# A change to a kernel

A Trainium2 kernel in raw Bass. Each change is traced through the code before it is run; then its result is given, and at the end why.

## The inputs

From the reference program:

~~~python
kernel_name = 'mk_hybrid_d1_jaxref_r8_3c020f'
~~~

The reference program's inputs, by name, type and shape:

~~~text
L0_attn_a_hidden_states: float32 [4, 512, 128]
L0_attn_a_rms1_w: float32 [128]
L0_attn_a_rms2_w: float32 [128]
L0_attn_a_in_proj_w: float32 [128, 512]
L0_attn_a_conv_w: float32 [256, 1, 4]
L0_attn_a_conv_b: float32 [256]
L0_attn_a_x_proj_w: float32 [256, 96]
L0_attn_a_dt_proj_w: float32 [64, 256]
L0_attn_a_dt_proj_b: float32 [256]
L0_attn_a_A_log: float32 [256, 16]
L0_attn_a_D_skip: float32 [256]
L0_attn_a_out_proj_w: float32 [256, 128]
L0_attn_a_router_w: float32 [128, 8]
L0_attn_a_Wg: float32 [8, 128, 512]
L0_attn_a_Wu: float32 [8, 128, 512]
L0_attn_a_Wd: float32 [8, 512, 128]
L0_attn_b_W_dq: float32 [64, 128]
L0_attn_b_W_uq: float32 [128, 64]
L0_attn_b_W_dkv: float32 [64, 128]
L0_attn_b_W_uk: float32 [128, 64]
L0_attn_b_W_uv: float32 [128, 64]
L0_attn_b_W_o: float32 [128, 128]
L0_ffn_w_gate: int32 [384, 128]
L0_ffn_w_up: int32 [384, 128]
L0_ffn_w_down: int32 [128, 384]
~~~

## The kernel

This version passes the check below. Parts that the changes do not touch are left out, as marked.

~~~python
from contextlib import ExitStack
import concourse.bass as bass
from concourse import mybir
F32 = mybir.dt.float32
BF16 = mybir.dt.bfloat16
F32R = mybir.dt.float32r
I32 = mybir.dt.int32
U32 = mybir.dt.uint32
ALU = mybir.AluOpType
ACT = mybir.ActivationFunctionType
AX = mybir.AxisListType.X
P = 128
EPS = 1e-5
NEG = -1.0e38
class Chain:
    def __init__(self, eng, sem):
        self.eng, self.sem, self.n = eng, sem, 0
# ... lines 18 to 21 left out
def build(nc, x_in, rms1_w, rms2_w, in_proj_w, conv_w, conv_b, x_proj_w, dt_proj_w, dt_proj_b,
          A_log, D_skip, out_proj_w, router_w, Wg, Wu, Wd, W_dq, W_uq, W_dkv, W_uk, W_uv, W_o,
          w_gate, w_up, w_down, out):
    NB, L, D = x_in.shape
    NT = NB * L // P
    TB = L // P
    DI = in_proj_w.shape[1] // 2
    CT = DI // P
    NS = A_log.shape[1]
    DC = conv_w.shape[2]
    RK = dt_proj_w.shape[0]
    NE, _, FF = Wg.shape
    FT = FF // P
    HID = w_gate.shape[0]
    HT = HID // P
    QL, KVL = W_dq.shape[0], W_dkv.shape[0]
    NH, HS = 16, D // 16
    HG = 4
    HB = 2
    HL = HB * L
    QS = float(HS) ** -0.5
    DQ = 1.0 / 127.0
    assert HT == 3 and FF == L and D == P and L == 512 and CT == 2 and FT == 4 and NH == HG * 4
    xd = x_in.rearrange("b (j p) d -> b p j d", p=P)
    od = out.rearrange("b (j p) d -> b p j d", p=P)
    ctx = ExitStack()
    with ctx:
        def sb(name, shape, dt=F32):
            return ctx.enter_context(nc.sbuf_tensor(name, shape, dt))
        def sem(name):
            return ctx.enter_context(nc.semaphore(name))
        ps = ctx.enter_context(nc.psum_tensor("ps", [P, 8, 512], F32))
        def bank(k, n=1):
            return ps[:, k, :] if n == 1 else ps[:, k:k + n, :]
        x = sb("x", [P, NT, D])
        with nc.sbuf_tensor("r_rounded", [P, NB, L], F32R) as r_rounded:
            pass
        r = sb("r", [P, NT, D])
        NROW = D + 2
        nbr = sb("nb", [P, 2, TB, NROW])
        nb = nbr[:, :, :, 0:D]
        with nc.sbuf_tensor("xT_rounded", [P, 2, L], F32R) as xT_rounded:
            pass
        xT = sb("xT", [P, 2, L])
        stats = sb("stats", [P, NT, 6])
        mv = sb("mv", [P, NT, 2])
        small = sb("small", [P, 4, NT])
        ident = sb("ident", [P, P])
        cmask = sb("cmask", [P, L])
        identb = sb("identb", [P, P], BF16)
        kmask = sb("kmask", [P, P], BF16)
        neghalf = sb("neghalf", [P, NT])
        wgT = sb("wgT", [P, HID], F32R)
        wuT = sb("wuT", [P, HID], F32R)
        wdT = sb("wdT", [P, HT, D])
        mT = sb("mT", [P, D])
        vx = sb("vx", [P, D])
        w1c = sb("w1c", [P, 1])
        w2c = sb("w2c", [P, 1])
        rw = sb("rw", [P, NE])
        wtok = sb("wtok", [P, NT, NE + 2])
        iota8 = sb("iota8", [P, NE])
        wqq = sb("wqq", [P, D])
        m8 = sb("m8", [P, NT])
        LATE = 16 * L
        SPARE = 32
        HIDDEN_AT = 32 * 1024 - SPARE
        LATE_AT = HIDDEN_AT + 2 * HT * L
        ARENA = LATE_AT + LATE
        H2T_AT, XE_AT = 4112, LATE_AT + 13 * L
        with (nc.sbuf_tensor("below_h2T", [P, H2T_AT], F32),
              nc.sbuf_tensor("h2T_rounded", [P, NB, L], F32R) as h2T_rounded,
              nc.sbuf_tensor("below_hidden", [P, HIDDEN_AT - H2T_AT - NB * L], F32),
              nc.sbuf_tensor("hidden_rounded", [P, NB, L], F32R) as hidden_rounded,
              nc.sbuf_tensor("below_xE", [P, XE_AT - HIDDEN_AT - NB * L], F32),
              nc.sbuf_tensor("xE_rounded", [P, L], F32R) as xE_rounded):
            pass
        arena = sb("arena", [P, ARENA])
        at = [0]
        def carve(shape, dt=F32):
            n = 1
            for s in shape:
                n *= s
            words = n if dt != BF16 else n // 2
            a = arena[:, at[0]:at[0] + words]
            at[0] += words
            assert at[0] <= ARENA, at[0]
            if dt != F32:
                a = a.bitcast(dt)
            names = " ".join(f"a{i}" for i in range(len(shape)))
            if len(shape) == 1:
                return a
            return a.rearrange(f"p ({names}) -> p {names}", **{f"a{i}": s for i, s in enumerate(shape)})
# ... lines 115 to 220 left out
        SL = 3
# ... lines 222 to 228 left out
        qq = carve([SL, NH // 2, L], BF16)
# ... lines 230 to 238 left out
        kz = carve([SL, 2, NH // 2, L], BF16)
# ... lines 240 to 251 left out
        pts = (pt[:, 0], pt[:, 1], r[:, :, :].rearrange("p (g k) d -> p g (k d)", g=4))
# ... lines 253 to 278 left out
        def kslot(b):
            return (SL - 1 - b) % SL
# ... lines 281 to 309 left out
        s_ones = [sem(f"ones_placed{b}") for b in range(SL)]
# ... lines 311 to 356 left out
        s_ws = sem("block_weights_copied")
        s_dn = sem("down_done")
        s_yb = sem("block_output_ready")
        s_yst = [sem(f"block_output_stored{k}") for k in range(YR)]
        s_nb2 = sem("second_token_numbers")
        s_ga = [sem(f"outputs_gathered{b}") for b in range(NB)]
        s_cb = sem("expert_outputs_added")
        s_dst = sem("block_targets_ready")
        s_xr = sem("residual_added")
        s_fn = sem("ffn_normalised")
        s_ft = sem("ffn_transposed")
        s_fxT = sem("ffn_xT_ready")
        s_fxl = sem("ffn_xT_low_part_ready")
        s_fg = sem("ffn_gate_done")
        s_fu = sem("ffn_up_done")
        s_fs = sem("ffn_silu_done")
        s_fh = sem("ffn_hidden_ready")
        s_fd = sem("ffn_down_done")
        s_fa = sem("ffn_added")
        s_an = sem("attn_normalised")
        s_at = sem("attn_transposed")
        s_axT = sem("attn_xT_ready")
        s_aq = sem("attn_qk_done")
        s_av = sem("attn_v_done")
        s_qh = sem("first_part_ready")
        s_qr = sem("rest_ready")
        s_qp = sem("parts_ready")
        s_qk = [[sem(f"{w}_rows_placed{b}") for w in "qk"] for b in range(NB)]
        s_qz = [sem(f"q_zeros_placed{b}") for b in range(NB)]
        s_vv = sem("v_ready")
        s_s1 = sem("scores_q_major")
        s_mx = sem("row_max_ready")
        s_m3 = sem("max_parts_ready")
        s_mt = sem("max_transposed")
        s_mr = sem("max_rows_ready")
        s_mp = [sem(f"max_rows_placed{q}") for q in range(2)]
        s_s2 = sem("scores_k_major")
        s_ex = sem("exp_done")
        s_pv = sem("pv_done")
        s_ot = sem("o_copied")
        s_ott = sem("o_transposed")
        s_yn = sem("attn_divided")
        s_ya = sem("attn_added")
        block = ctx.enter_context(nc.Block())
        def wait(eng, s, n):
            if not isinstance(n, int) or n > 0:
                eng.wait_ge(s, n)
        def tiles(b):
            return slice(TB * b, TB * b + TB)
        max_rows = bank(7).bitcast(BF16)[0:6 * (NH // 4), 0:L]
        def ffn_input(p, b):
            high = ((xT_rounded[:, 0, :], xT_rounded[:, 1, :], xE_rounded[:, :], xT_rounded[:, 0, :])[b] if p
                    else h2T_rounded[:, b, :])
            return high, (hidden_rounded if p else r_rounded)[:, b, :]
        def hidden(p, b):
            return pt[:, b % 2, 0:HT, :] if p else fhh[:, b % 2, :, :]
        def o_bank(b, qt):
            return 6 if b == NB - 1 and qt % 2 else 7
        def half_of(i):
            return (0, i) if i < FIRST else (1, i - FIRST)
        def rows_of(h, a, b):
            if h == 0:
                return xg0[:, a:b, :]
            return xg1[:, a:b, :] if b <= CH[1][-2] else xg2[:, a - CH[1][-2]:b - CH[1][-2], :]
        def puts_before(i):
            return len([n for n in range(i) if n % YR == i % YR])
        def block_row(i):
            return yb1[:, i, :] if i < FIRST else yb[:, i % YR, :]
        def expert_of(eng, i):
            h, k = half_of(i)
            if h and k < NE:
                return slice(k, k + 1)
            if k == (NE if h else 0):
                eng.wait_ge(s_eb, h + 1)
            n = k - NE if h else k
            return bass.ds(eng.value_load(ebt[0:1, h, n:n + 1], min_val=0, max_val=NE - 1), 1)
        def tiles_of(h):
            return slice(2 * TB * h, 2 * TB * h + 2 * TB)
        DT = (2, 4, 4, 4)
        X_BANK = (4, 0, 4, 4)
        OUT_BANK = (4, 5, 6, 7)
        def state_of(b, n):
            return b * NS + n
        POOL_LAG, SUM_LAG = 2, 2
# ... lines 441 to 499 left out
                 (turn(P), ao[:, :], ident[:], True, aoT[:, :], 0),
                 (turn(P), adq[0:QL, :], auqT[0:QL, :], False, wqq[:], n0 + 1),
                 (turn(P), auqT[0:QL, :], adq[0:QL, :], False, aqqT[:, :], n0 + 1),
                 (turn(KVL), auv[:, 0:KVL], aoT[:, :], False, av[0:KVL, :], n0 + 2),
                 (turn(KVL), auk[:, 0:KVL], aqqT[:, :], False, akT[0:KVL, :], n0 + 4),
                 (turn(P), adkv[0:KVL, :], akT[0:KVL, :], False, mT[:], n0 + 6),
                 (turn(P), adkv[0:KVL, :], av[0:KVL, :], False, vx[:], n0 + 5)]
        NPREP = len(prep)
        PREP_AT = [2, 4, 6, 52, 54, 56]
        first_1 = NS * HB
        AHEAD = {3: ("xi", 0, 0), 5: ("xi", 0, 1), 7: ("xi", 1, 0), 8: ("xi", 1, 1), 9: ("taps", 0, 0), 10: ("taps", 0, 1),
                 11: ("z", 0, 0), 12: ("taps1", 0, 0), 13: ("taps1", 0, 1), 14: ("z", 0, 1), 15: ("taps", 1, 0),
                 16: ("taps", 1, 1), 18: ("taps1", 1, 0), 19: ("taps1", 1, 1), 22: ("x_proj", 0, 0), 24: ("dt_proj", 0, 0),
                 28: ("x_proj", 1, 0), 30: ("dt_proj", 1, 0), first_1 + 2: ("out_proj", 0, 0), 58: ("z", 1, 0), 61: ("z", 1, 1)}
        COPY_AT = {(5, 1): ("xi", 0, 0), (7, 1): ("xi", 0, 1), (9, 1): ("xi", 1, 0), (10, 1): ("xi", 1, 1),
                   (12, 1): ("conv", 0, 0), (13, 1): ("z", 0, 0), (15, 1): ("conv", 0, 1), (16, 1): ("z", 0, 1),
                   (21, 1): ("silu", 0, 0), (24, 1): ("rows", 0, 0), (26, 0): ("abs", 0, 0), (26, 1): ("relu", 0, 0),
                   (27, 0): ("abs", 0, 1), (27, 1): ("relu", 0, 1), (28, 0): ("exp", 0, 0), (29, 0): ("log", 0, 0),
                   (30, 1): ("rows", 1, 0), (32, 0): ("abs", 1, 0), (32, 1): ("relu", 1, 0), (33, 0): ("abs", 1, 1),
                   (33, 1): ("relu", 1, 1), (34, 0): ("exp", 1, 0), (35, 0): ("log", 1, 0),
                   (36, 0): ("squares", 0, 0), (36, 1): ("squares", 1, 0), (38, 0): ("norm", 0, 0), (38, 1): ("norm", 1, 0),
                   (40, 1): ("input", 0, 0), (41, 0): ("input", 1, 0),
                   (60, 1): ("z", 1, 0)}
        SILU_AT = 21
        XI_BANK, Z_BANK = ((5, 5), (5, 4)), ((4, 4), (4, 4))
        DELTA_AT = {4: 1, 30: 2, 36: 3}
        RESIDUAL_AT = first_1 + 3
        ROUTE_AT = {"power": first_1 + 6, "h2turn": first_1 + 7, "router": first_1 + 9,
                    "top": first_1 + 11, "rank": first_1 + 12, "fill": first_1 + 13, "slots": first_1 + 15}
        TOKENS_AT = first_1 + 1
        SCATTER_FROM = first_1 + 16
        turns = (((0, 0, 0), (0, 2, P)), ((1, 0, 0), (1, 2, P)), ((0, 1, 0), (1, 1, 2 * P)), ((0, 3, 0),), ((1, 3, 0),))
        TURNS = len(turns)
        PAIRS, UNITS, LAG = NH // 2, (NH // 4) * TB, 2
        HP = PAIRS // 2
        uses = {"qk": "qk_rest", "o_turn": "o_add", "f_turn": "f_low"}
        PATTERN = (("maxima", 0, "use", "maxima", 1, "values", "maxima", "short"),
                   (0, "use", "maxima", 1, "maxima", "short"))
        ramp = {(1, 1): [("combine", 2), ("f_norm", 0, 2)], (2, 0): [("f_normalise", 0, 2), ("f_turn", 0, 2)],
                (2, 1): [("f_low", 0, 2), ("combine", 3), ("f_norm", 0, 3)], (3, 0): [("tile", 2, 0), ("f_normalise", 0, 3)],
                (3, 1): [("tile", 2, 1), ("f_turn", 0, 3)], (4, 0): [("f_low", 0, 3), ("tile", 2, 2)], (4, 1): [("tile", 3, 0), ("f_down", 2)],
                (5, 0): [("tile", 3, 1), ("f_add", 2)], (5, 1): [("tile", 3, 2), ("f_down", 3), ("f_add", 3)]}
        steps, later, use = [("f_down", 1), ("f_add", 1)], [], []
        for a in range(NB * PAIRS + HP + LAG):
            b, j = divmod(a, PAIRS)
            for n in range(1, NB):
                if a == max(0, PAIRS * n - 10):
                    later += [("norm", n), None, ("normalise", n), ("turn", n), ("qk", n, 0), ("qk", n, 1), ("vals", n)]
            turn_n = 0
            for i in range(2):
                c = 2 * (a - HP - LAG) + i
                unit = 0 <= c < NB * UNITS
                for part in PATTERN[i]:
                    if part == "maxima":
                        if b < NB:
                            steps.append(("maxima", b, j, turn_n))
                        turn_n += 1
                    elif part in (0, 1):
                        if unit:
                            steps.append(("scores", c, part))
                    elif part == "values":
                        if 2 <= c <= NB * UNITS:
                            steps += [("values", c - 2), ("values", c - 1)]
                            if c % UNITS == 0:
                                o = c // UNITS - 1
                                later = [("o_turn", o, qt) for qt in range(TB)] + later
                                if o < NB - 1:
                                    later += [("f_norm", 1, o), ("f_normalise", 1, o), ("f_turn", 1, o)]
                    elif part == "use":
                        steps += use
                        use = []
                    elif later:
                        short = later.pop(0)
                        if short:
                            steps.append(short)
                            if short[0] in uses:
                                use = [(uses[short[0]],) + short[1:]]
                steps += ramp.get((a, i), [])
            if b < NB and j % HP == HP - 1:
                steps.append(("split_max", b, j // HP))
                later = [None, ("place_max", b, j // HP)] + later
        for c in range(NB * UNITS - 2, NB * UNITS):
            steps.append(("values", c))
        steps += use
        last = NB - 1
        in_moe = {0: [("h2norm",), ("h2turn", 0)], 1: [("h2turn", 1), ("carry",)], 2: [("route",), ("top",)],
                  3: [("rank",), ("slots",)], 5: [("targets", 0), ("shift",)], 7: [("exps",)], 9: [("weights",)],
                  10: [("add_r", 0)], 11: [("add_r", 1)], 12: [("add_r", 2)], 13: [("add_r", 3)], 18: [("targets", 1)],
                  27: [("combine", 0), ("f_norm", 0, 0)], 28: [("f_normalise", 0, 0)], 29: [("f_turn", 0, 0), ("f_low", 0, 0)],
                  30: [("combine", 1), ("f_norm", 0, 1)], 31: [("f_normalise", 0, 1)], 32: [("f_turn", 0, 1), ("f_low", 0, 1)],
                  33: [("f_down", 0)], 34: [("f_add", 0), ("norm", 0)], 35: [("normalise", 0)], 36: [("turn", 0)],
                  37: [("qk", 0, 0)], 38: [("qk_rest", 0, 0), ("qk", 0, 1)], 39: [("qk_rest", 0, 1), ("vals", 0)]}
        tile_after = {30: (0, 0), 31: (0, 1), 32: (0, 2), 34: (1, 0), 35: (1, 1), 36: (1, 2)}
        items = []
        for i in range(NBLK):
            items.append(("block", i))
            if i in tile_after:
                items.append(("tile",) + tile_after[i])
        NITEM = len(items)
        left = [part for short in later if short
                for part in ([short, ("f_low",) + short[1:]] if short[0] == "f_turn" else [short])]
        before = [("o_turn", last, 0), ("o_turn", last, 1)] + left
        in_ffn = {(0, 0): [("o_add", last, 0), ("o_turn", last, 2), ("o_add", last, 1)],
                   (0, 1): [("o_turn", last, 3), ("o_add", last, 2)], (0, 2): [("o_add", last, 3), ("f_norm", 1, 3)],
                  (1, 0): [("f_normalise", 1, 3)], (1, 1): [("f_turn", 1, 3), ("f_low", 1, 3)]}
        last_ffn = before + [event for events in in_ffn.values() for event in events]
        def item(*what):
            return items.index(what)
        def tile_number(p, b, f):
            return (p * NB + b - 2) * HT + f
        assert PREPS[-1].stop == NPREP
        def attend(parts, events):
            for name, *args in events:
                if name in parts:
                    parts[name](*args)
        @block.sync
        def _(sp):
            for b in range(NB):
                sp.dma_start(x[:, tiles(b), :], xd[b]).then_inc(s_x[b], 16)
            sp.wait_ge(s_w, 16 * len(loads))
            for dst, src in (
                (wint[:, 0, :].rearrange("p (t d) -> p t d", t=HT), w_gate.rearrange("(t p) d -> p t d", p=P)),
                (wint[:, 1, :].rearrange("p (t d) -> p t d", t=HT), w_up.rearrange("(t p) d -> p t d", p=P)),
                (wint[:, 2, :], w_down),
                (adq[0:QL, :], W_dq), (auq[:, 0:QL], W_uq), (adkv[0:KVL, :], W_dkv),
                (auk[:, 0:KVL], W_uk), (auv[:, 0:KVL], W_uv), (ao[:, :], W_o),
            ):
                sp.dma_start(dst, src).then_inc(s_aw, 16)
            sp.dma_start(wde[:, :, :].rearrange("p e (t d) -> p e t d", t=FT),
                         Wd.rearrange("e (t p) d -> p e t d", p=P)).then_inc(s_wg, 16)
            sp.wait_ge(s_zr, 1)
            all_rows = moe_rows.rearrange("(p q) d -> p q d", p=P)
            for q in (0, BLANK):
                w = min(BLANK, NBLK - q)
# ... lines 634 to 694 left out
            def place_ones(b):
                sp.wait_ge(s_rows, 1)
                sp.wait_ge(s_kz, b + 1)
                for r in range(2):
                    sp.dma_start(kz[64 * r + QR:64 * r + QR + 24:8, kslot(b), r, :, :],
                                 onesr[0:3, :].unsqueeze(1).to_broadcast([3, PAIRS, L])).then_inc(s_ones[b], 16)
            def place_zeros(b):
                if b == 2:
                    sp.wait_ge(s_fu, tile_number(0, NB - 1, HT - 1) + 1)
                for r in range(2):
                    sp.dma_start(qq[64 * r + QR:64 * r + 64:8, b % SL, :, :],
                                 zeror[0:8, :].unsqueeze(1).to_broadcast([8, PAIRS, L])
                                 ).then_inc(s_qz[b], 16)
            def place(b, w, parts, halves=(0, 1)):
                g = kslot(b) if w else b % SL
                for n, part in enumerate((Q_PARTS, K_PARTS)[w]):
                    if part in parts and w == 0:
                        sp.dma_start(qq[n:P:8, g, :, :], qp[:, w, part, :]).then_inc(s_qk[b][w], 16)
                    elif part in parts:
                        for r in halves:
                            sp.dma_start(kz[64 * r + n:64 * r + 64:8, g, r, :, :],
                                         qp[64 * r:64 * r + 64, w, part, :]).then_inc(s_qk[b][w], 16)
            def place_first(b, w):
                if b >= SL:
                    sp.wait_ge(s_s2, 2 * UNITS * (b - SL + 1))
                if w == 0 and b:
                    if b < SL:
                        place_ones(b)
                    place_zeros(b)
                sp.wait_ge(s_qh, 2 * b + w + 1)
                place(b, w, (0,))
            def place_rest(b, w):
                sp.wait_ge(s_qp, 2 * (2 * b + w) + 2)
                place(b, w, (1, 2), (0,) if (b, w) == (0, 1) else (0, 1))
            place_ones(0)
            place_zeros(0)
            load_outputs(0)
            load_outputs(1)
            parts = dict(qk=place_first, qk_rest=place_rest)
            for i in range(NBLK):
                attend(parts, in_moe.get(i, []))
            load_outputs(2)
            load_outputs(3)
            attend(parts, steps)
            for b in range(NB):
                sp.wait_ge(s_fa, NB + b + 1)
                sp.dma_start(od[b], x[:, tiles(b), :]).then_inc(s_out, 16)
            sp.wait_ge(s_out, 16 * NB)
        @block.gpsimd
        def _(pool):
            G = nc.gpsimd
            ch = Chain(pool, s_pch)
            G.memset(ident[:], 0.0)
            G.memset(cmask[:], 0.0)
            G.memset(kmask[:], 0.0)
            ch.link(G.memset(neghalf[:], -0.5))
            G.affine_select(out=ident[:], in_=ident[:], compare_op=ALU.not_equal, fill=1.0, base=0,
                            pattern=[[-1, P]], channel_multiplier=1).then_inc(s_const, 1)
            G.affine_select(out=cmask[:, L - P:L], in_=cmask[:, L - P:L], compare_op=ALU.is_ge, fill=NEG,
                            base=0, pattern=[[-1, P]], channel_multiplier=1)
            G.affine_select(out=kmask[:], in_=kmask[:], compare_op=ALU.is_ge, fill=NEG,
                            base=0, pattern=[[1, P]], channel_multiplier=-1)
            G.iota(iota8[:], pattern=[[1, NE]], base=0, channel_multiplier=0,
                   allow_small_or_imprecise_dtypes=True)
            G.memset(onesq[:, :], 1.0)
            ch.link(G.memset(tri[:, :], 1.0))
            G.affine_select(out=tri[:, :], in_=tri[:, :], compare_op=ALU.is_gt, fill=0.0, base=0,
                            pattern=[[1, P]], channel_multiplier=-1)
            G.memset(mk[:, TH, :], 0.0)
            G.memset(ones8[:, :], 1.0)
            G.iota(iota_b[:, :], pattern=[[1, SECOND - NE]], base=0, channel_multiplier=0,
                   allow_small_or_imprecise_dtypes=True)
            G.iota(iota_full[:, :], pattern=[[P, NE]], base=P, channel_multiplier=0,
                   allow_small_or_imprecise_dtypes=True)
            G.iota(iota_rest[:, :], pattern=[[-P, NE]], base=(NE - 1) * P, channel_multiplier=0,
                   allow_small_or_imprecise_dtypes=True)
            ch.link(G.iota(iota_carry[:, :], pattern=[[P, NE]], base=FIRST * P, channel_multiplier=0,
                           allow_small_or_imprecise_dtypes=True))
            pool.sem_inc(s_const, 1)
            numbers = nbr.rearrange("p c j d -> p (c j) d")
            G.iota(numbers[:, :, D], pattern=[[2 * P, TH]], base=0, channel_multiplier=2,
                   allow_small_or_imprecise_dtypes=True)
            ch.link(G.memset(blank.rearrange("p q d -> p (q d)"), 0.0))
            G.memset(blank[:, :, D:D + 1], FAR).then_inc(s_zr, 1)
            asked = [0]
            def powers(col, width):
                asked[0] += 1
                pool.wait_ge(s_var, asked[0])
                G.tensor_tensor(small[:, 2, col:col + width], small[:, 1, col:col + width],
                                neghalf[:, col:col + width], ALU.pow).then_inc(s_rstd, 1)
            def two_powers(h):
                asked[0] += 1
                pool.wait_ge(s_var, asked[0])
                sl = tiles_of(h)
                G.tensor_tensor(small[:, 2:4, sl], small[:, 0:2, sl], neghalf[:, sl].unsqueeze(1).to_broadcast([P, 2, 2 * TB]),
                                ALU.pow).then_inc(s_rstd, 1)
            def mean_powers(h):
                asked[0] += 1
                pool.wait_ge(s_var, asked[0])
                sl = tiles_of(h)
                ch.link(G.tensor_scalar(small[:, 1, sl], small[:, 3, sl], 1.0 / D, EPS, ALU.mult, ALU.add))
                G.tensor_tensor(small[:, 2, sl], small[:, 1, sl], neghalf[:, sl], ALU.pow).then_inc(s_rstd, 1)
            for h in range(HB):
                two_powers(h)
# ... lines 799 to 845 left out
            for j in range(NST - SCATTER_FROM, 2 * TH):
                scatter(0, j // 2, j % 2)
            for b in range(HB, NB):
                powers(TB * b, TB)
            pool.wait_ge(s_sc[0], 16 * 2 * TH)
            ch.link(G.iota(numbers[:, :, D], pattern=[[2 * P, TH]], base=2 * NTOK, channel_multiplier=2,
                           allow_small_or_imprecise_dtypes=True))
            G.iota(unused[:, :], pattern=[[1, NBLK]], base=4 * NTOK, channel_multiplier=NBLK,
                   allow_small_or_imprecise_dtypes=True).then_inc(s_nb2, 1)
            def clear_keys(b):
                G.memset(kz[:, kslot(b), :, :, :].rearrange("p r j l -> p (r j l)").bitcast(F32), 0.0).then_inc(s_kz, 1)
            def clear_values(b):
                v1 = vv[:, b].rearrange("p t h w -> p (t h) w")
                ch.link(G.memset(v1, 0.0))
                G.memset(v1[:, :, HS:HS + 1], 1.0).then_inc(s_vpad, 1)
            pool.wait_ge(s_op, NB)
            G.memset(onesr[:, :], 1.0)
            G.memset(zeror[:, :], 0.0).then_inc(s_rows, 1)
            def norm(b):
                powers(TB * b, TB)
            def add_output(b, qt):
                pool.wait_ge(s_yn, b * TB + qt + 1)
                G.tensor_tensor(x[:, TB * b + qt, :], x[:, TB * b + qt, :], yn[:, qt, :], ALU.add).then_inc(s_ya, 1)
            def split_qk(b, w):
                n = 2 * b + w
                pool.wait_ge(s_qr, n + 1)
                if b:
                    pool.wait_ge(s_qk[b - 1][w], 16 * (7, 14)[w])
                G.tensor_copy(qp[:, w, 1, :], qr[:, w, :]).then_inc(s_qp, 1)
                pool.wait_ge(s_qp, 2 * n + 1)
                G.tensor_tensor(qp[:, w, 2, :], qr[:, w, :], qp[:, w, 1, :], ALU.subtract).then_inc(s_qp, 1)
            def split_max(b, q):
                k, n = b % 2, 2 * b + q
                pool.wait_ge(s_mx, (2 * b + q + 1) * HP * TURNS)
                wait(pool, s_mt, n - 3)
                js = slice(HP * q, HP * q + HP)
                src, rest = nm[:, k, :, :, js], nr[:, k, :, :, js]
                first, second, third = (m3[:, k, q, :, :, c, :] for c in range(3))
                ch.link(G.tensor_copy(first, src))
                ch.link(G.tensor_tensor(rest, src, first, ALU.subtract))
                ch.link(G.tensor_copy(second, rest))
                G.tensor_tensor(third, rest, second, ALU.subtract).then_inc(s_m3, 1)
            parts = dict(norm=norm, f_norm=lambda p, b: norm(b), qk_rest=split_qk, split_max=split_max,
                         o_add=add_output)
            for q in range(len(CH[0]) - 1):
                pool.wait_ge(s_xg[0][q], 16)
            pool.wait_ge(s_h2, NB)
            for t in range(TH):
                for k in range(2):
                    scatter(1, t, k)
            for i in range(FIRST):
                put_block(i)
            for i in range(FIRST + 1, NBLK):
                put_block(i - 1)
                if i == FIRST + 2:
                    pool.wait_ge(s_wpc, NPREP)
                    clear_keys(0)
                if FIRST + 4 <= i < FIRST + 4 + NB - 1:
                    if i == FIRST + 6:
                        for k in range(YR):
                            pool.wait_ge(s_yst[k], 16 * (FIRST // YR))
                    clear_values(i - FIRST - 4)
                attend(parts, in_moe.get(i, []))
            put_block(NBLK - 1)
            pool.wait_ge(s_fd, 2)
            clear_values(NB - 1)
            attend(parts, steps + last_ffn)
        @block.scalar
        def _(act):
            S = nc.scalar
            ch = Chain(act, s_ach)
            for dst, src in loads:
                act.dma_start(dst, src).then_inc(s_w, 16)
            S.preload_act_table(ACT.Exp)
            act.wait_ge(s_w, 16 * len(loads))
            S.activation(aneg[:, :, :], aneg[:, :, :], ACT.Exp).then_inc(s_aexp, 1)
            def mamba_input(h, c, k):
                act.wait_ge(s_tr, HB * h + c + 1)
                S.activation(mamba_in(h, c), bank(k), ACT.Copy, scale=w1c[:, 0:1]).then_inc(s_xT, 1)
            for c in range(HB):
                mamba_input(0, c, c)
            def moe_input(b):
                act.wait_ge(s_tr2, b + 1)
                S.activation(h2T[:, b, :], bank((4, 5, 7, 7)[b]), ACT.Copy, scale=w2c[:, 0:1]).then_inc(s_h2T, 1)
            def prep_copies(q):
# ... lines 931 to 1027 left out
            def copy_ahead(what, c, e):
# ... lines 1029 to 1053 left out
                elif what == "norm":
# ... lines 1055 to 1105 left out
            def clear_keys(b):
                S.copy(kz[:, kslot(b), :, :, :].rearrange("p r j l -> p (r j l)").bitcast(F32).rearrange(
# ... lines 1108 to 1122 left out
            def vals(b):
# ... lines 1124 to 1126 left out
            def place_max(b, q):
# ... lines 1128 to 1133 left out
                for r in range(2):
                    act.dma_start(qq[64 * r + QR:64 * r + QR + 24:8, b % SL, HP * q:HP * q + HP, :],
                                  mrow[3 * HP * r:3 * HP * (r + 1), q, :]).then_inc(s_mp[q], 16)
            def exps(c, q):
                kt = c % TB
# ... lines 1139 to 1143 left out
                S.activation(pts[c % 3][:, 2 * q:2 * q + 2, kt * P:L], ps[:, 2 * q:2 * q + 2, kt * P:L],
                             ACT.Exp).then_inc(s_ex, 1)
# ... lines 1146 to 1154 left out
            parts = dict(f_turn=f_turn, turn=turn, qk=first_part, vals=vals, place_max=place_max, scores=exps, values=outputs,
# ... lines 1156 to 1164 left out
            parts["tile"] = ramp_tile
# ... lines 1166 to 1185 left out
            for m, what in enumerate(items):
# ... lines 1187 to 1190 left out
                if what[0] == "block":
# ... lines 1192 to 1195 left out
                    attend(parts, in_moe.get(i, []))
            parts["combine"] = clear_last
# ... lines 1198 to 1200 left out
            for n, part in enumerate(K_PARTS):
                if part:
                    act.dma_start(kz[64 + n:P:8, kslot(0), 1, :, :], qp[64:P, 1, part, :]).then_inc(s_qk[0][1], 16)
            clear_keys(1)
            attend(parts, steps)
            attend(parts, before)
            for b in range(NB):
                for f in range(HT):
                    tile_silu(tile_number(1, b, f))
                    attend(parts, in_ffn.get((b, f), []))
        @block.vector
        def _(dve):
# ... lines 1213 to 1259 left out
            V.tensor_copy(identb[:], ident[:])
# ... lines 1261 to 1297 left out
            def fill_blocks(ranks):
# ... lines 1299 to 1301 left out
                ch.link(V.tensor_tensor(scmp[:, 0:NE, :], tot.unsqueeze(2).to_broadcast([P, NE, NE]),
                                        iota_full[:, :].unsqueeze(1).to_broadcast([P, NE, NE]), ALU.is_ge))
# ... lines 1304 to 1313 left out
            def first_slots(ranks):
# ... lines 1315 to 1318 left out
                ch.link(V.tensor_tensor(past, rho, by_tile(limit[:, :]), ALU.is_ge))
# ... lines 1320 to 1339 left out
            def second_slots(ranks):
# ... lines 1341 to 1345 left out
                V.tensor_tensor(past, rho, by_tile(carry_room[:, :]), ALU.is_ge)
# ... lines 1347 to 1443 left out
            for g in range(NST):
# ... lines 1445 to 1464 left out
                if g == ROUTE_AT["fill"]:
# ... lines 1466 to 1519 left out
            def norm(b):
                dve.wait_ge(s_fa, b + 1)
                layernorm_start(b)
            def f_norm(p, b):
# ... lines 1524 to 1564 left out
            parts = dict(norm=norm, normalise=normalise_block, f_norm=f_norm, f_normalise=f_normalise, f_low=f_low, qk_rest=rest_part,
# ... lines 1566 to 1590 left out
            parts.update(f_add=lambda b: add(0, b), tile=lambda b, f: hid(0, b, f))
            for m, what in enumerate(items):
                dve.wait_ge(s_sg, m + 1)
                dve.wait_ge(s_u2, m + 1)
                if what[0] == "block":
# ... lines 1596 to 1600 left out
                    attend(parts, in_moe.get(i, []))
# ... lines 1602 to 1606 left out
            attend(parts, steps)
            attend(parts, before)
            for b in range(NB):
                for f in range(HT):
# ... lines 1611 to 1613 left out
                    attend(parts, in_ffn.get((b, f), []))
            add(1, NB - 1)
        @block.tensor
        def _(pe):
            T = nc.tensor
            def mm(o, l, rr, start=True, stop=True):
                return T.matmul(o, l, rr, start=start, stop=stop)
# ... lines 1621 to 1628 left out
            def prepare(q):
# ... lines 1630 to 1632 left out
                for o, l, rr, turned, _, _ in prep[PREPS[q]]:
                    (T.transpose(o, l, rr) if turned else mm(o, l, rr)).then_inc(s_wp, 1)
# ... lines 1635 to 1639 left out
            def router(h):
                pe.wait_ge(s_h2T, HB * h + HB)
                for c in range(HB):
                    for j in range(TB):
                        t = c * TB + j
                        last = mm(ps[:, (4, 7)[h], t * NE:t * NE + NE], h2T[:, HB * h + c, j * P:j * P + P], rw[:])
                last.then_inc(s_rt, 1)
            def rank(h):
# ... lines 1648 to 1650 left out
                mm(o, tri[:, :], m, stop=False)
                for t in range(1, TH + 1):
                    last = mm(o[:, t * NE:], onesq[:, :], m[:, 0:(TH + 1 - t) * NE], start=False, stop=(t == TH))
                last.then_inc(s_rk, 1)
            pe.wait_ge(s_w, 16 * len(loads))
            def x_proj(h, c):
                last_bank = X_BANK[HB * h + c]
                for e in range(CT):
                    last = mm(ps[0:RK + 2 * NS, last_bank, :], xpw[:, e, :], xc[:, e, c * L:c * L + L],
                              start=(e == 0), stop=(e == CT - 1))
                last.then_inc(s_pj, 1)
            def dt_proj(h, c):
                pe.wait_ge(s_dts, HB * h + c + 1)
                for e in range(CT):
                    mm(bank(DT[HB * h + c] + e), dtw[0:RK, e * P:e * P + P], dts[0:RK, c, :]).then_inc(s_dtp, 1)
            def out_proj(h, behind=None):
                pe.wait_ge(s_yg, 2 * h + 2)
                for c in range(HB):
                    for j in range(TB):
                        for e in range(CT):
                            last = mm(ps[:, OUT_BANK[HB * h + c], j * P:j * P + P], zs[:, e, c * L + j * P:c * L + j * P + P],
# ... lines 1672 to 1675 left out
            def taps(o, c, some):
                for k in some:
                    last = mm(o, convd[:, k, :], xip[:, c, 0, 1 + k:1 + k + L], start=(k == 0), stop=(k == DC - 1))
                return last
            def inputs_0():
                for c in range(HB):
                    pe.wait_ge(s_xT, c + 1)
                    banks = ((2, 3, 4, 5), (6, 7, 0, 1))[c]
                    for m in range(4):
                        mm(bank(banks[m]), ipw[:, m * P:m * P + P], mamba_in(0, c)).then_inc(s_ip, 1)
# ... lines 1686 to 1699 left out
            def taps_1(o, c, some):
                for k in some:
                    last = mm(o, convd1[:, k, :], xip[:, c, 1, 1 + k:1 + k + L], start=(k == 0), stop=(k == DC - 1))
                return last
            def ahead(what, c, e):
                if what == "xi":
# ... lines 1706 to 1710 left out
                    mm(bank(XI_BANK[c][e]), ipw[:, e * P:e * P + P], mamba_in(1, c)).then_inc(s_ip, 1)
                elif what == "z":
# ... lines 1713 to 1717 left out
                    mm(bank(Z_BANK[c][e]), ipw[:, (2 + e) * P:(3 + e) * P], mamba_in(1, c)).then_inc(s_ip, 1)
# ... lines 1719 to 1741 left out
            def skip(b):
                c = b % HB
                for e in range(CT):
                    mm(bank(e), dskd[:, e, :], xc[:, e, c * L:c * L + L], stop=False)
            def ysum(g):
# ... lines 1747 to 1751 left out
                for e in range(CT):
                    last = mm(bank(e), ident[:], src[:, e, :], start=False, stop=(g % NS == NS - 1))
# ... lines 1754 to 1776 left out
            def sum_turned(g, j):
                pe.wait_ge(s_hs, TB * (turn_count(g) - 1) + j + 1)
                for e in range(CT):
                    last = mm(ps[:, e, j * P:j * P + P], turned_chunk(j)[:, e * P:e * P + P], ident[:],
# ... lines 1781 to 1841 left out
            def gate_up(i):
# ... lines 1843 to 1846 left out
                for f in range(FT):
                    fs = slice(f * P, f * P + P)
                    last = mm(ps[:, m % 2, fs], wst[:, i % 2, 0, fs], xh[:, i % 2, :])
                last.then_inc(s_g, 1)
                wait(pe, s_hm, m - 1)
                for f in range(FT):
                    fs = slice(f * P, f * P + P)
                    last = mm(ps[:, 2 + m % 2, fs], wst[:, i % 2, 1, fs], xh[:, i % 2, :])
                last.then_inc(s_u2, 1)
            def down(i, e):
                pe.wait_ge(s_hm, item("block", i) + 1)
                wait(pe, s_yb, i)
                for f in range(FT):
                    last = mm(ps[:, 6, 0:D], hs[:, i % 2, f * P:f * P + P],
# ... lines 1861 to 1871 left out
                for j in range(TB):
                    last = T.transpose(ps[:, 7, j * P:j * P + P], nb[:, b % 2, j, :], ident[:])
                last.then_inc(s_at, 1)
            def qk(b, w):
                bank7((s_qh, s_qr), (2 * b + w + 1,) * 2)
                pe.wait_ge(s_axT, b + 1)
                mm(bank(7), (wqq, mT)[w][:], xA[:, 0:L]).then_inc(s_aq, 1)
            def vals(b):
                bank7((s_vv,), (b + 1,))
                for j in range(TB):
                    last = mm(ps[:, 7, j * P:j * P + P], xA[:, j * P:j * P + P], vx[:])
                last.then_inc(s_av, 1)
            def maxima(b, j, n):
                if j == n == 0:
                    for w in range(2):
                        pe.wait_ge(s_qk[b][w], 16 * (7, 14)[w])
                    pe.wait_ge(s_qz[b], 32)
                    if b < SL:
                        pe.wait_ge(s_ones[b], 32)
                m = (b * PAIRS + j) * TURNS + n
                wait(pe, s_mx, m - 1)
                for r, qt, col in turns[n]:
                    w = (qt + 1) * P
                    last = mm(ps[:, 4 + m % 2, col:col + w], qq[:, b % SL, j, qt * P:qt * P + P],
                              kz[:, kslot(b), r, j, 0:w])
                last.then_inc(s_s1, 1)
            def place_max(b, q):
                n = 2 * b + q
                pe.wait_ge(s_m3, n + 1)
                bank7((s_mr,), (n + 1,))
                for qt in range(TB):
                    last = T.transpose(max_rows[:, qt * P:qt * P + P],
                                       m3[:, b % 2, q, qt, :, :, :].rearrange("p r c j -> p (r c j)"), identb[:])
                last.then_inc(s_mt, 1)
            def scores(c, q):
                b, u, kt = c // UNITS, c // TB % 4, c % TB
                if c == q == 0:
                    pe.wait_ge(s_fh, tile_number(0, NB - 1, HT - 1) + 1)
                if c % (UNITS // 2) == 0 and q == 0:
                    pe.wait_ge(s_mp[u // 2], 32 * (b + 1))
                wait(pe, s_ex, 2 * (c - 1) + q + 1)
                for r in range(2):
                    mm(ps[:, 2 * q + r, kt * P:L], kz[:, kslot(b), r, 2 * u + q, kt * P:kt * P + P],
                       qq[:, b % SL, 2 * u + q, kt * P:L], stop=False)
                for r in range(2):
                    last = mm(ps[:, 2 * q + r, kt * P:kt * P + P], identb[:], kmask[:], start=False)
                last.then_inc(s_s2, 1)
            def values(c):
                b, u, kt = c // UNITS, c // TB % 4, c % TB
                pe.wait_ge(s_ex, 2 * c + 2)
                if c == 0:
                    pe.wait_ge(s_fa, NB)
                if kt == 0:
                    wait(pe, s_ot, c // TB)
                for g in range(4):
                    last = mm(ps[32 * g:32 * g + 32, 6, kt * P:L], vv[:, b, kt, 4 * u + g, :],
                              pts[c % 3][:, g, kt * P:L], start=(kt == 0), stop=(kt == TB - 1))
                last.then_inc(s_pv, 1)
            def finish(b, qt):
                pe.wait_ge(s_ot, 4 * (b + 1))
                if o_bank(b, qt) == 7:
                    bank7((s_yn,), (b * TB + qt + 1,))
                elif qt > 1:
                    pe.wait_ge(s_yn, b * TB + qt - 1)
                for u in range(4):
                    last = T.transpose(ps[:, o_bank(b, qt), u * P:u * P + P], ot[:, u, qt * P:qt * P + P], ident[:])
                last.then_inc(s_ott, 1)
            def f_turn(p, b):
                pe.wait_ge(s_fn, p * NB + b + 1)
                bank7((s_fxl,), (p * NB + b + 1,))
                for j in range(TB):
                    last = T.transpose(ps[:, 7, j * P:j * P + P], nb[:, b % 2, j, :], ident[:])
                last.then_inc(s_ft, 1)
            parts = dict(f_turn=f_turn, turn=turn, qk=qk, vals=vals, maxima=maxima, place_max=place_max, scores=scores,
                         values=values, o_turn=finish, h2turn=turn_last, route=lambda: router(1), rank=rank_last)
            pe.wait_ge(s_wg, 16 * (2 * NE + 1))
            def two_parts(o, w, f, p, b):
                high, low = ffn_input(p, b)
                mm(o, w[:, f * P:f * P + P], high, stop=False)
                return mm(o, w[:, f * P:f * P + P], low, start=False)
            def moe_tile(b, f):
                m = item("tile", b, f)
                pe.wait_ge(s_fxl, b + 1)
                wait(pe, s_sg, m - 1)
                two_parts(bank(m % 2), wgT, f, 0, b).then_inc(s_g, 1)
                wait(pe, s_hm, m - 1)
                two_parts(bank(2 + m % 2), wuT, f, 0, b).then_inc(s_u2, 1)
            def ffn_tile(p, b, f):
                n = tile_number(p, b, f)
                pe.wait_ge(s_fxl, p * NB + b + 1)
                wait(pe, s_fh, n - 1)
                two_parts(bank(n % 2), wgT, f, p, b).then_inc(s_fg, 1)
                two_parts(bank(2 + n % 2), wuT, f, p, b).then_inc(s_fu, 1)
            def ffn_down(p, b):
# ... lines 1966 to 1976 left out
                for t in range(TB):
                    for f in range(HT):
                        last = mm(ps[:, o, t * P:t * P + P], src[:, f, t * P:t * P + P],
                                  wdT[:, f, :], start=(f == 0), stop=(f == HT - 1))
                last.then_inc(s_fd, 1)
            parts.update(f_down=lambda b: ffn_down(0, b), tile=lambda b, f: ffn_tile(0, b, f))
            expert = []
            for what in items:
# ... lines 1985 to 1994 left out
                attend(parts, in_moe.get(i, []))
            down(NBLK - 1, expert[-1])
            pe.wait_ge(s_hm, NITEM)
            attend(parts, steps)
            attend(parts, before)
            for b in range(NB):
                for f in range(HT):
# ... lines 2002 to 2004 left out
                    attend(parts, in_ffn.get((b, f), []))
# ... lines 2006 to 2027 left out
~~~

## The check

Each version is built for the chip and then run in the instruction-level simulator with its race detector on. The run must end, and the outputs must be finite and agree with the reference within bounds. A version can fail by a data race, a semaphore race, a deadlock, NaN or inf, wrong values, a read of memory that it has not written, or a refusal by the build. The simulator fills memory that was never written with NaN and refuses most reads of bytes that still belong to an earlier tile.

## Change 1, to the kernel above

~~~diff
--- before.py
+++ after.py
@@ -69,7 +69,6 @@
         ident = sb("ident", [P, P])
         cmask = sb("cmask", [P, L])
         identb = sb("identb", [P, P], BF16)
-        kmask = sb("kmask", [P, P], BF16)
         neghalf = sb("neghalf", [P, NT])
         wgT = sb("wgT", [P, HID], F32R)
         wuT = sb("wuT", [P, HID], F32R)
@@ -396,6 +395,7 @@
         s_ot = sem("o_copied")
         s_ott = sem("o_transposed")
         s_yn = sem("attn_divided")
+        s_cl = sem("later_keys_cleared")
         s_ya = sem("attn_added")
         block = ctx.enter_context(nc.Block())
         def wait(eng, s, n):
@@ -746,14 +746,11 @@
             ch = Chain(pool, s_pch)
             G.memset(ident[:], 0.0)
             G.memset(cmask[:], 0.0)
-            G.memset(kmask[:], 0.0)
             ch.link(G.memset(neghalf[:], -0.5))
             G.affine_select(out=ident[:], in_=ident[:], compare_op=ALU.not_equal, fill=1.0, base=0,
                             pattern=[[-1, P]], channel_multiplier=1).then_inc(s_const, 1)
             G.affine_select(out=cmask[:, L - P:L], in_=cmask[:, L - P:L], compare_op=ALU.is_ge, fill=NEG,
                             base=0, pattern=[[-1, P]], channel_multiplier=1)
-            G.affine_select(out=kmask[:], in_=kmask[:], compare_op=ALU.is_ge, fill=NEG,
-                            base=0, pattern=[[1, P]], channel_multiplier=-1)
             G.iota(iota8[:], pattern=[[1, NE]], base=0, channel_multiplier=0,
                    allow_small_or_imprecise_dtypes=True)
             G.memset(onesq[:, :], 1.0)
@@ -885,7 +882,13 @@
                 ch.link(G.tensor_tensor(rest, src, first, ALU.subtract))
                 ch.link(G.tensor_copy(second, rest))
                 G.tensor_tensor(third, rest, second, ALU.subtract).then_inc(s_m3, 1)
-            parts = dict(norm=norm, f_norm=lambda p, b: norm(b), qk_rest=split_qk, split_max=split_max,
+            def clear_later(c, q):
+                kt = c % TB
+                pool.wait_ge(s_ex, 2 * c + q + 1)
+                tile = pts[c % 3][:, 2 * q:2 * q + 2, kt * P:kt * P + P]
+                G.affine_select(out=tile, in_=tile, compare_op=ALU.is_ge, fill=0.0, base=0,
+                                pattern=[[0, 2], [1, P]], channel_multiplier=-1).then_inc(s_cl, 1)
+            parts = dict(scores=clear_later, norm=norm, f_norm=lambda p, b: norm(b), qk_rest=split_qk, split_max=split_max,
                          o_add=add_output)
             for q in range(len(CH[0]) - 1):
                 pool.wait_ge(s_xg[0][q], 16)
@@ -1911,14 +1914,12 @@
                     pe.wait_ge(s_mp[u // 2], 32 * (b + 1))
                 wait(pe, s_ex, 2 * (c - 1) + q + 1)
                 for r in range(2):
-                    mm(ps[:, 2 * q + r, kt * P:L], kz[:, kslot(b), r, 2 * u + q, kt * P:kt * P + P],
-                       qq[:, b % SL, 2 * u + q, kt * P:L], stop=False)
-                for r in range(2):
-                    last = mm(ps[:, 2 * q + r, kt * P:kt * P + P], identb[:], kmask[:], start=False)
+                    last = mm(ps[:, 2 * q + r, kt * P:L], kz[:, kslot(b), r, 2 * u + q, kt * P:kt * P + P],
+                              qq[:, b % SL, 2 * u + q, kt * P:L])
                 last.then_inc(s_s2, 1)
             def values(c):
                 b, u, kt = c // UNITS, c // TB % 4, c % TB
-                pe.wait_ge(s_ex, 2 * c + 2)
+                pe.wait_ge(s_cl, 2 * c + 2)
                 if c == 0:
                     pe.wait_ge(s_fa, NB)
                 if kt == 0:
~~~

### Trace

**Step 1. Hunks in order.**
- `kmask` ([P, P] BF16, 256 bytes per partition) goes; later tensors move down by 256 bytes.
- `s_cl`, "later_keys_cleared", is a new semaphore.
- Pool: `G.memset(kmask[:], 0.0)` and the `affine_select` on `kmask` go.
- Pool: a new `clear_later(c, q)` is bound to `scores`. It waits on `s_ex`, rewrites a [P, 2, 128] piece of `pts[c % 3]` and increments `s_cl`.
- PE `scores`: the `identb`/`kmask` matmuls go; the first matmuls take the default start and stop, in banks 2q and 2q+1.
- PE `values`: the wait on `s_ex` for 2c+2 becomes one on `s_cl` for 2c+2.

**Step 2. The removed tensor.** No printed line still names `kmask`. `identb` is still written by `V.tensor_copy(identb[:], ident[:])` and used in `place_max`. The aliases laid before `r`, `xT` and `arena` are each made within the space of the tensor that follows, so they do not depend on `kmask`. A shift of 256 bytes keeps 4-byte alignment. Space shrinks.

**Step 3. Pool start-up.** Neither removed instruction had an increment or a link. `ch.link(G.memset(neghalf...))` still stands between the memsets and `affine_select` on `ident`, and `s_const` still gets one increment there and one from `pool.sem_inc(s_const, 1)`. Counts are unchanged.

**Step 4. Is the mask the same one?** The old one kept 0 where query column i minus partition p was at least 0, and NEG elsewhere, on score columns kt*P to kt*P+P. The new one has `pattern=[[0, 2], [1, P]], channel_multiplier=-1`, `base=0`, `is_ge`, `fill=0.0`. Partition p is key kt*P+p, since `kz[..., kt * P:kt * P + P]` is the stationary operand. Column i is query kt*P+i. Entry p=5, i=4 gives -1 and becomes 0; p=5, i=5 is kept. The step of 0 over 2 repeats the test for both heads. Columns from (kt+1)*P on are all later queries and need no mask. For kt=3 the slice is 384:512, the whole written range. For q=1 the groups are 2:4, those written by the exps for q=1.

**Step 5. Operand legality.** `pts[2]` is a view of `r`, F32 [P, 4, 512]. `pt[:, k]` also serves as the FFN hidden, so it is arena SBUF. The dtype of `pt` is in a line left out. Both are SBUF, so GpSimd may touch them; partitions come from dim 0. No PSUM operand goes to Pool.

**Step 6. PSUM flags.** The old pair opened with start and closed with the mask matmul. Now each r has one matmul over kt*P:L, at most 512 fp32, one bank, with start set. It overwrites what it covers. The exps read exactly kt*P:L of banks 2q and 2q+1. No column is read unwritten, and `s_s2` still gets one increment per (c, q), on the last of the two matmuls; PE matmuls complete in order, so the first is covered. `place_first`'s count of 2*UNITS*(b-SL+1) on `s_s2` remains right.

**Step 7. Order of exp, clear, values.** c=0: Pool waits `s_ex` 1 and clears groups 0:2, then waits 2 and clears 2:4. PE `values(0)` waits `s_cl` 2. Middle, c=17, q=1: Pool waits 36; PE waits 36. Last, c=63: 128 and 128. `s_ex` has one incrementer, ScalarE, in (c, q) order, and `s_cl` has only Pool. Reaching 2c+2 on `s_cl` requires the q=1 clear, which itself followed `s_ex` at 2c+2, so the unmasked columns are ordered as well.

**Step 8. Reuse of the slot.** Can exps(c+3) overwrite `pts[c % 3]` while Pool clears it? Any guard for the matmul's read of the slot must come after `values(c)`, signalled on `s_pv`, and `values(c)` follows both clears. The exps' own waits are in lines left out; the printed increment `last.then_inc(s_pv, 1)` is the signal for that reuse. The later FFN writes into `pt` likewise follow the last values. The two clears of one c touch disjoint groups, and every Pool core works on its own partitions, so no cross-core hazard arises.

**Step 9. Can Pool's new place in the order lock up?** Pool walks `steps`. For even c the order is scores(c,0), use, scores(c,1), values(c-2), values(c-1). values(c-1) needs clear(c-1,1), an earlier event. exps(c) need the slot of c-3, whose values stand earlier: for c=4, values(1) came in step c=2 or c=3's predecessor. Correction: values(0) and values(1) are both issued at c=2, after its scores; for c=5, values(2) is issued at c=4. Both precede.

Pool's other events between clears: `split_max(b, q)` follows the 20 maxima that it counts, and `s_mt` n-3 belongs to a `place_max` four halves back. Scores for b=0 start at a=6, while split_max(0,0) comes at a=3, and its `place_max` is the second item in the short list. `o_add` follows its `o_turn`, placed after all sixteen units' values. `split_qk(3, 0)` waits on block 2's placements. SP's `place_first(3, 0)` needs `s_s2` at 32, that is c=15 at a=13, while qk(3,0) enters from a=14. `wait_ge(s_fd, 2)` precedes `steps` on Pool and needs f_down(0,1), the first PE step, before any score. No wait points forward.

**Step 10. Finiteness of exp.** Formerly forbidden entries held about -1e38 and gave 0. Now ScalarE evaluates exp(score minus row max), where the maximum covers allowed keys only (`cmask`). A forbidden key may exceed it, so exp can be above 1. Fp32 overflows only past about 88. Queries and keys come from a layernormed input and the product weights `wqq`, `mT`; for ordinary weight scales the difference is a few units. The weight draws are not printed. Even an inf would be replaced by `affine_select`, which selects and does not multiply, so values and the row sum (the ones column of `vv`) never see it, unless the simulator objects to the intermediate itself.

**Step 11. Cost of the semaphore.** One more is taken out of the 256 on the core, of which some are reserved; the total in use cannot be formed from the printed lines.

**Step 12. Weighing.** No ordering, flag or index fault came out. The riskiest new access is Pool's in-place rewrite of `pts[c % 3]`, closed by `pool.wait_ge(s_ex, 2 * c + q + 1)` before it and `pe.wait_ge(s_cl, 2 * c + 2)` after it. The remaining doubt is an exp overflow ahead of the mask, which depends on input scale. The forecast is a pass.

Verdict before the run: it passes the check (chance of passing: 82 in 100).

### Result

The version produced NaN or inf.

~~~text
NonfiniteError: dt.float32@ps_set:[[4096, 128], [1, 1024]]_acted has 899 nonfinite elements, 0.685882568359375%
~~~

## Trying a fix

The message counts 899 nonfinite values in a ScalarE result read from `ps`: 128 partitions by 1024 contiguous words. That shape matches `exps` with kt=0, two banks of 512; 899/131072 is the printed percentage. Step 10 raised this overflow but dismissed it with an estimate of a few units. Removing the `identb`/`kmask` matmuls leaves forbidden scores unmasked. The row maximum likely covers allowed keys only, so some differences exceed about 88 and Exp gives inf before `clear_later` can run. A repair must bound Exp's argument without the mask matmul. Allowed differences are at most zero apart from rounding, so clamping at zero keeps them. Widening the maximum instead could underflow every allowed key. Every kt shares the one `exps` line.

~~~diff
--- before.py
+++ after.py
@@ -1145,6 +1145,8 @@
                         act.wait_ge(s_xr, NB)
                 act.wait_ge(s_s2, 2 * c + q + 1)
-                S.activation(pts[c % 3][:, 2 * q:2 * q + 2, kt * P:L], ps[:, 2 * q:2 * q + 2, kt * P:L],
-                             ACT.Exp).then_inc(s_ex, 1)
+                score = ps[:, 2 * q:2 * q + 2, kt * P:L]
+                ch.link(S.activation(score, score, ACT.Relu, scale=-1.0))
+                S.activation(pts[c % 3][:, 2 * q:2 * q + 2, kt * P:L], score,
+                             ACT.Exp, scale=-1.0).then_inc(s_ex, 1)
             def outputs(c):
                 if c % TB == TB - 1:
~~~

Relu of the negated score, then Exp with scale -1, evaluates exp(min(score, 0)), which never exceeds 1; Pool still zeroes forbidden entries. `ch.link` likely orders the in-place PSUM write before Exp, and PE rewrites these banks only after `s_ex`, whose count is unchanged. The new risks are the left-out body of `link`, the left-out waits and clamping by rounding; a fault hidden behind the overflow may remain. A pass is likely. Chance of passing: 83 in 100.

The patched version passed the check.

The pass confirms that bounding Exp's argument removes the nonfinite result; the body of `link` and the lines that apply `cmask` to the maximum are left out, so those two points are inferred, and the patched version was not run on a chip. The patch cures the fault and keeps Pool's clear. It adds one ScalarE instruction per `(c, q)` and clamps to zero any allowed difference that rounding had made positive. Only columns `kt * P:kt * P + P` need the clamp; that narrower form was not run.

## Why change 1 failed

Subtracting a row maximum bounds the exponential only for entries which that maximum covers. This is arithmetic: the code's `turns` stop at the query's own 128-key block, and within it `cmask` marks the later keys. Before the change, `kmask` added `NEG = -1.0e38` to those keys ahead of `ACT.Exp`, so each gave 0 whatever its score.

On a chip the overflow would occur too, but `fill=0.0` would replace it before `values` reads. How the select treats an inf was not run, so harm is unclear.

The trace in hindsight. Step 10 reached the right place and closed it wrongly. It assumed that "the difference is a few units" from a layernormed input, though it noted that the weight draws are not printed. No printed line bounds the excess, and `wqq` and `mT` are products of projection weights.

The step also leaned on the later select to excuse an inf, while the check names nonfinite values as a failure and the step itself left open that the simulator might object to the intermediate.

Step 12 ranked the in-place rewrite of `pts[c % 3]` as the riskiest access. Its ordering is sound, and the patched version passed with that rewrite and its two waits in place. The riskiest new operation was the unmasked `ACT.Exp`.

To carry over. When a causal mask moves from before the exponential to after it, check that the subtracted maximum covers the entries still to be masked. If it covers allowed keys only, the subtraction does not bound the exponential of the others. Their argument must be bounded in another way, for instance by a clamp, and a later clear does not hide an inf from a check on each result.
